# A change to a kernel

A Trainium2 kernel in raw Bass. Each change is traced through the code before it is run; then its result is given, and at the end why.

## The inputs

The reference program's inputs, by name, type and shape:

~~~text
L0_attn_x: float32 [2, 1024, 512]
L0_attn_Wq: float32 [512, 512]
L0_attn_bq: float32 [512]
L0_attn_Wk: float32 [128, 512]
L0_attn_bk: float32 [128]
L0_attn_Wv: float32 [128, 512]
L0_attn_bv: float32 [128]
L0_attn_Wo: float32 [512, 512]
L0_attn_bo: float32 [512]
L0_ffn_gate_w: float32 [1408, 512]
L0_ffn_up_w: float32 [1408, 512]
L0_ffn_down_w: float32 [512, 1408]
L0_ffn_gate_s: float32 [1408]
L0_ffn_up_s: float32 [1408]
L0_ffn_down_s: float32 [512]
~~~

## The kernel

This version passes the check below. Parts that the changes do not touch are left out, as marked.

~~~python
import itertools
from contextlib import ExitStack
import numpy as np
import concourse.bass as bass
import concourse.mybir as mybir
F32 = mybir.dt.float32
F32R = mybir.dt.float32r
BF16 = mybir.dt.bfloat16
ALU = mybir.AluOpType
ACT = mybir.ActivationFunctionType
AX = mybir.AxisListType
B, T, D = 2, 1024, 512
NKV, HD, F = 8, 16, 1408
KT = D // 128
FI = F // 128
NG = B * NKV
LEAD = 4
NP_ = 8
QPART = (0, 1, 0)
KPART = (0, 0, 1)
KEPT = 6
NC_ = 16 * len(KPART)
class Count:
    def __init__(self, sem):
        self.sem, self.v, self.after = sem, 0, {}
    def next(self, key=None, n=1):
        self.v += n
        self.after[key] = self.v
        return self.sem, n
    def at(self, key=None):
        return self.sem, self.after.get(key, 1)
# ... lines 32 to 34 left out
    def wait_ge(self, sem, value):
        if value > self.passed.get(sem, 0):
            self.passed[sem] = value
            self.e.wait_ge(sem, value)
class Blank:
    def __getattr__(self, name):
        return lambda *a, **k: self
    def __enter__(self):
        return self
    def __exit__(self, *a):
        return False
# ... lines 46 to 52 stand in the diff
    tscr = nc.dram_tensor("tscr", [3, 512, 512], F32, kind="Internal").ap()
    rscr = nc.dram_tensor("rscr", [8, 8, 1024], F32, kind="Internal").ap()
    with ExitStack() as ctx:
        def sb(name, shape, dt=F32):
            return ctx.enter_context(nc.sbuf_tensor(name, shape, dt))
        base_wo = 32 * ((nc.sbuf_base + 31) // 32)
        wo = sb("wo", [128, KT, 512])
# ... lines 60 to 62 left out
        ds = sb("ds", [128, 512])
        bv = sb("bv", [128, 128])
        bqk = sb("bqk", [128, 5])
        gs = sb("gs", [128, FI])
        us = sb("us", [128, FI])
# ... lines 68 to 81 left out
        A = sb("A", [128, 17152])
        wqk = A[:, 0:2560].rearrange("p (m k c) -> p m k c", m=5, k=KT)
        wv = A[:, 2560:3072].rearrange("p (k c) -> p k c", k=KT)
        xT = A[:, 3072:7168].rearrange("p (h k t) -> p h k t", h=2, k=KT)
        cosT = A[:, 7168:8192]
        sinT = A[:, 8192:9216]
# ... lines 88 to 96 stand in the diff
        Bn = sb("Bn", [128, NB_])
        def at(name, off, shape, dt=F32):
            return nc.alloc_sbuf_tensor_at(name, shape, dt, offset=base + off)
        sel = at("sel", base_a - base + 4 * 14720, [128, 6, 128], F32R)
# ... lines 101 to 118 left out
        Qt, Kt = [], []
# ... lines 120 to 125 left out
        Vflat = Bn[:, o:o + 2208]
# ... lines 127 to 136 left out
        PSA = ctx.enter_context(nc.psum_tensor("PSA", [128, 4, 512], F32))
        PS2 = ctx.enter_context(nc.psum_tensor("PS2", [128, 3, 512], F32))
        PV = ctx.enter_context(nc.psum_tensor("PV", [128, 512], F32))
# ... lines 140 to 163 left out
        def bank(i):
            return PS2[:, i, :] if i < 3 else PV[:, :]
        def cols_of(i, h):
            return [t[:, 512 * h:512 * h + 512] for t in (qraw[i], qrots[i], cosT, sinT)]
# ... lines 168 to 170 left out
        def count(name):
            counts.append(Count(ctx.enter_context(nc.semaphore(name))))
            return counts[-1]
        def counts_of(name, keys):
# ... lines 175 to 181 stand in the diff
        swapped_in = counts_of("swapped_in", range(2))
        rows_in = counts_of("rows_in", range(3))
        max_in = counts_of("max_in", range(3))
        max_out = counts_of("max_out", range(2))
        num_out = counts_of("num_out", range(2))
        num_in = counts_of("num_in", range(2))
        den_in, rec_out, rec_in = count("den_in"), count("rec_out"), count("rec_in")
        x1_out = counts_of("x1_out", range(1, 4))
# ... lines 190 to 196 stand in the diff
        act_ev, act_hi, act_pick = count("act_ev"), count("act_hi"), count("act_pick")
        act_split, act_exp, act_pv = count("act_split"), count("act_exp"), count("act_pv")
# ... lines 199 to 205 stand in the diff
        pool_ms = count("pool_ms")
        pool_one, pool_cs, pool_rope = count("pool_one"), count("pool_cs"), count("pool_rope")
        pool_split, pool_xb, pool_at = count("pool_split"), count("pool_xb"), count("pool_at")
        pool_low, pool_ve, pool_add = count("pool_low"), count("pool_ve"), count("pool_add")
# ... lines 210 to 212 left out
        stream = [(n, qt, g) for n in range(NG) for qh in range(2) for qt in range(4 * qh, 4 * qh + 4)
# ... lines 214 to 227 left out
        x_at = {(part // 2, 8 * (part % 2)): (0, part) for part in range(4)}
        x_at.update({(2 + part // 2, 5 + 8 * (part % 2)): (1, part) for part in range(4)})
        ffn_at, low_at = {}, {}
        for i in range(FI):
            ffn_at.setdefault(divmod(11 * 16 + 5 + 8 * (i // 2) + 3 * (i % 2), 16), []).append(i)
            low_at.setdefault(divmod(11 * 16 + 4 + 8 * (1, 1, 2, 3, 3, 4, 4, 5, 5, 6, 7)[i], 16), []).append(i)
# ... lines 234 to 248 stand in the diff
        for c in range(4 * SPLIT):
            for p in range(len(pieces(c))):
                score_bank[c, p] = len(score_bank) % 3
        oldest = len(score_bank)
        last_ring = [oldest % 3, (oldest + 1) % 3, (oldest + 2) % 3, 4, 5]
        for i, (u, g) in enumerate(itertools.product(range(SPLIT, U), crosswise)):
# ... lines 255 to 282 left out
        def gate_bank(x, q, j):
            if x and q == 2:
                return PS2[:, score_bank[4 * U - 3 + j, 0], :]
            return PSA[:, 2 * ffn_slots(x)[q] + j, :]
        def fill_series():
            return {u: 2 for u in range(U - 8, U)}
        def steps_done(u):
# ... lines 290 to 297 stand in the diff
            def product(ps, b, m, h, k, first, last, done=None):
                if b == 0 and m in (0, 4):
                    w.wait_ge(*landed[f"wq{m}"].at())
                    w.wait_ge(*landed[f"xT{h}{k}"].at())
                    pairs = [(wqk[:, m, k, :], xT[:, h, k, :])]
                elif b == 0:
                    w.wait_ge(*pool_split.at(("x0", h, k)))
                    w.wait_ge(*pool_split.at(("w0", m)))
                    pairs = [(v[m][:, k, :], t[4 * h + k][:, :]) for v, t in ((wh0, xh0), (wl0, xh0), (wh0, xl0))]
                else:
                    w.wait_ge(*pool_split.at(("x", h)))
                    w.wait_ge(*pool_split.at(("w", m)))
                    hi, lo = xh[4 * h + k][:, :], xl[:, h, k, :]
                    pairs = [(wh[m][:, k, :], hi), (wl[m][:, k, :], hi), (wh[m][:, k, :], lo)]
                for i, (v, t) in enumerate(pairs):
                    end = i == len(pairs) - 1
                    op = e.matmul(ps, v, t, start=first and i == 0, stop=last and end)
                    if end and done:
                        op.then_inc(*done)
            def fill(i, h, *ks):
# ... lines 318 to 327 stand in the diff
                c = slice(512 * h, 512 * h + 512)
                e.matmul(ps, sel[:, m0, :], hi_r[i][:, c], start=True, stop=False)
                e.matmul(ps, sel[:, m0 + 1, :], lo_r[i][:, c], start=False, stop=True).then_inc(
                    *pe_pick.next((i, h, m0)))
            def project_half(j, h, i, ks):
                b, m = jobs[j]
                clear(bank_free[i])
                for k in ks:
                    done = pe_proj.next((b, m, h)) if k == KT - 1 else None
                    product(bank(i), b, m, h, k, k == 0, k == KT - 1, done)
                if ks[-1] == KT - 1:
                    bank_free[i] = act_ev.at((b, m, h))
            def value_rows(b, t, i):
                h = t // 4
                w.wait_ge(*landed["wv"].at())
                if b == 0:
                    for k in range(KT):
                        w.wait_ge(*landed[f"xT{h}{k}"].at())
                else:
                    w.wait_ge(*landed[f"xTb{h}"].at())
                clear(bank_free[i])
                c = slice(128 * (t % 4), 128 * (t % 4) + 128)
                for k in range(KT):
                    op = e.matmul(bank(i)[:, c], xT[:, h, k, c], wv[:, k, :], start=(k == 0), stop=(k == KT - 1))
                if t % 4 == 3:
                    op.then_inc(*pe_val.next((b, h)))
                    bank_free[i] = dve_val.at((b, h))
            def maxima_half(j):
# ... lines 356 to 358 left out
                n, qt, g = stream[k]
                s = slot_of(k)
                clear(first_half_free[s] if h == 0 and first_half_free[s] else slot_free[s])
                if h == 0:
                    if n == 0:
                        for point in first_rows[qt // 4]:
                            w.wait_ge(*point)
# ... lines 366 to 372 stand in the diff
                if h == 1:
                    op.then_inc(*pe_max.next(k))
                    slot_free[s] = dve_max[s].at(k)
                    first_half_free[s] = dve_max[s].at((k, 0)) if by_halves(k) else None
            def scores(u, g, p=0):
                n, v = divmod(u, 16)
                qh, kt = divmod(v, 8)
# ... lines 380 to 383 left out
                if n == 0:
                    for point in first_rows[qh]:
                        w.wait_ge(*point)
# ... lines 387 to 389 left out
                e.matmul(score_tile(i)[:, cols], Kt[n % 3][rows, 128 * kt:128 * kt + 128],
                         Qt[n % 3][rows, g % 2, 512 * qh + cols.start:512 * qh + cols.stop], start=True, stop=True).then_inc(
# ... lines 392 to 410 left out
            def out_project(x, b, t2, banks, frees):
                for j in range(2):
                    t = 2 * t2 + j
                    ps = banks[j]
                    clear(frees[j])
                    c = slice(128 * t, 128 * t + 128)
                    for k in range(KT):
                        if b == 0:
                            w.wait_ge(*pool_split.at(("at", k)))
                            w.wait_ge(*pool_split.at(("wo", k)))
# ... lines 421 to 427 left out
                        else:
                            w.wait_ge(*landed["wo2"].at())
# ... lines 430 to 435 left out
            def flag_sum():
# ... lines 437 to 440 left out
                e.matmul(slot_pair(s)[0:1, 0, 0:1], lowb[:, :], ones[:, :], start=True, stop=True).then_inc(*pe_flag.next())
                slot_free[s], first_half_free[s] = dve_flag.at("flag"), None
            def turn_rows(x, tb, pair):
                s = ffn_slots(x)["turn", 2 * tb + pair]
                ps = slot_pair(s)
# ... lines 446 to 448 left out
                w.wait_ge(*landed["id"].at())
# ... lines 450 to 503 left out
            def feed_forward(x):
# ... lines 505 to 541 left out
                        down(x, q - 1)
                rows = range(stays(x), 4 * FI)
                order = [(t, q) for t in range(2) for q in rows[:-1]] + [(t, 4 * FI - 1) for t in range(2)]
                for t, q in order + [(t, q) for t in (2, 3) for q in rows]:
# ... lines 546 to 600 stand in the diff
                    for h, i in enumerate(pair):
                        project_half(project_at[at_u], h, i, (0, 1, 2, 3))
                if at_u == values_at:
                    for t in range(8):
                        value_rows(1, t, pair[t // 4])
# ... lines 606 to 631 left out
            w.passed, bank_free[:], slot_free[:] = start
            with e.Else():
                feed_forward(False)
        def scalar(e):
# ... lines 636 to 647 stand in the diff
            def place(dst, src, point, key):
                w.wait_ge(*point)
                e.copy(dst, src).then_inc(*act_pick.next(key))
            def round_w(m):
                w.wait_ge(*landed[f"wq{m}"].at())
                e.copy(wh0[m][:, :, :], wqk[:, m]).then_inc(*act_split.next(("w0", m)))
            def round_x(*js):
                for j in js:
                    h, k = divmod(j, KT)
                    w.wait_ge(*landed[f"xT{h}{k}"].at())
                    e.copy(xh0[j][:, :], xT[:, h, k, :]).then_inc(*act_split.next(("x0", h, k)))
            def evacuate_raw(j, h, i):
                b, m = jobs[j]
                w.wait_ge(*pe_proj.at((b, m, h)))
                w.wait_ge(*landed["bqk"].at())
                if j < 2:
                    w.wait_ge(*parts_out[j].at((0, (4, 0)[j])))
                    w.wait_ge(*pe_pick.at(((0, 1, 0), (1, 1, 4))[j]))
                else:
                    w.wait_ge(*parts_out[j % 2].at(jobs[j - 2]))
                e.activation(qraw[j % 2][:, 512 * h:512 * h + 512], bank(i), ACT.Identity, bias=bqk[:, m:m + 1]).then_inc(
                    *act_ev.next((b, m, h)))
            def round_half(j, h):
                c = slice(512 * h, 512 * h + 512)
                w.wait_ge(*pool_rope.at((j, "rope")))
                e.copy(qrots[j % 2][:, c].bitcast(F32R), qraw[j % 2][:, c]).then_inc(*act_hi.next((j, h)))
# ... lines 674 to 681 left out
            def finish(u):
                if u % 8 == 7:
# ... lines 684 to 687 left out
                    e.copy(pvs[h % 2], PV[:, :]).then_inc(*act_pv.next(h))
            def turn_rows(x, tb, pair):
# ... lines 690 to 695 left out
                for j in range(2):
                    c0 = 256 * pair + 128 * j
                    e.copy(x1Tf[tb % 2][:, :, c0:c0 + 128],
                           PSA[:, 2 * s + j, :].rearrange("p (k c) -> p k c", k=KT)).then_inc(
# ... lines 700 to 704 left out
            def gate(x, q):
                i = q % FI
                w.wait_ge(*pe_gate.at((x, q)))
                w.wait_ge(*landed["gs"].at())
# ... lines 709 to 711 left out
                e.activation(sg[q % 2], gate_bank(x, q, 0), ACT.Silu, scale=gs[:, i:i + 1]).then_inc(
                    *act_silu.next((x, q)))
            def round_h(q):
# ... lines 715 to 723 left out
                e.copy(h_parts(q)[0][:, :], sg[q % 2]).then_inc(*act_h.next(q))
            def round_x1(tb, *ks):
                for k in ks:
                    w.wait_ge(*x1_in[tb].at())
                    hi, lo = x1Tx[tb % 2]
                    e.copy(hi[:, k, :], lo[:, k, :].bitcast(F32)).then_inc(*act_x.next(("x", tb, k)))
            def round_rows(k):
# ... lines 731 to 734 left out
                e.copy(ath1[k][:, :], AT[(4 + k) % 6]).then_inc(*act_parts.next(("rows", k)))
            def round_out(k):
                w.wait_ge(*landed["wo3"].at())
# ... lines 738 to 740 left out
                e.copy(woh1[k][:, :], wo[:, k, :]).then_inc(*act_parts.next(("out", k)))
            def feed_forward(x):
# ... lines 743 to 761 left out
                for q in range(2, 4 * FI):
# ... lines 763 to 765 left out
                    if q in (8, 9, 19, 20, 30, 31):
                        first = 2 * (q in (9, 20, 31))
                        round_x1(1 + (q >= 19) + (q >= 30), first, first + 1)
# ... lines 769 to 771 left out
                        round_rows(2)
                        round_rows(3)
                    if 12 <= q < 12 + KT:
# ... lines 775 to 807 stand in the diff
                    exponent(u, g)
                    if g == 2 and at_u in project_at:
                        for h, i in enumerate(free_banks(u)):
                            evacuate_raw(project_at[at_u], h, i)
# ... lines 812 to 823 left out
            w.passed = passed
            with e.Else():
                feed_forward(False)
# ... lines 827 to 840 stand in the diff
                e.tensor_tensor(lo_r[i][:, c], cols_of(i, h)[0], hi_r[i][:, c].bitcast(F32), ALU.subtract).then_inc(
                    *dve_lo.next((i, h)))
            def place(dst, src, point, key):
                w.wait_ge(*point)
                e.tensor_copy(dst, src).then_inc(*dve_pick.next(key))
            def add_values(b, h, i):
                w.wait_ge(*pe_val.at((b, h)))
                w.wait_ge(*landed["bv"].at())
                w.wait_ge(*pool_one.at())
                e.tensor_tensor(
                    Vp[:, b, 4 * h:4 * h + 4, :, 0:HD], bank(i).rearrange("p (t v c) -> p t v c", t=4, v=NKV),
                    bv[:, :].rearrange("p (o v c) -> p o v c", o=1, v=NKV).to_broadcast([128, 4, NKV, HD]),
                    ALU.add).then_inc(*dve_val.next((b, h)))
            def maximum(k, halves=(0, 1)):
# ... lines 855 to 857 left out
                g, qt = stream[k][2], stream[k][1]
# ... lines 859 to 861 left out
                if by_halves(k):
                    for h in halves:
                        w.wait_ge(*pe_max.at((k, 0) if h == 0 else k))
                        col = nmx[:, hh % 2, c0 + 16 * (h == 0):c0 + 16 * (h == 0) + 1]
                        e.tensor_reduce(col, slot_pair(s)[:, h, :], AX.X, ALU.max, negate=True).then_inc(
                            *dve_max[s].next((k, 0) if h == 0 else k))
                else:
                    w.wait_ge(*pe_max.at(k))
# ... lines 870 to 876 stand in the diff
                if k % 16 == 0 and k > 16 and apart(hh - 1):
# ... lines 878 to 889 stand in the diff
                w.wait_ge(*dve_ms.at(("high", hh)))
                e.tensor_tensor(msp[:, 16:32], top, msp[:, 0:16].bitcast(F32), ALU.subtract).then_inc(
                    *dve_ms.next(("low", hh)))
            def turn_max(hh):
# ... lines 894 to 896 left out
                e.transpose(mrow[:, hh % 2, :], msp[:, :].bitcast(F32)).then_inc(*dve_ms.next(("turn", hh)))
# ... lines 898 to 902 left out
            def measure_rows(src, points, key):
                for point in points + before_ln:
                    w.wait_ge(*point)
# ... lines 906 to 910 left out
            def scale_rows(rows, key, done, done_key):
                w.wait_ge(*pool_ve.at(("pow", key)))
                for j, row in enumerate(rows):
                    e.tensor_scalar(row, row, mv[:, j, 0:1], ve[:, 1, j:j + 1], ALU.subtract, ALU.mult).then_inc(
# ... lines 915 to 922 left out
            def add_rows(x, b, t2, banks):
                for j, row in enumerate(rows_of(b, t2)):
                    w.wait_ge(*pe_out.at((x, b, 2 * t2 + j)))
                    w.wait_ge(*pool_xb.at((b, 7)))
                    e.tensor_tensor(row, row, banks[j], ALU.add).then_inc(*dve_y.next((x, b, 2 * t2 + j)))
            def turn_rows(tb, pair):
                s = ffn_slots(True)["turn", 2 * tb + pair]
                w.wait_ge(*pe_score.at(64 * (NG - 1) - 1))
                for j in range(2):
# ... lines 932 to 935 left out
                    e.tensor_copy(hi, src).then_inc(*dve_x.next(("copy", tb, pair, j)))
                    w.wait_ge(*dve_x.at(("copy", tb, pair, j)))
                    e.tensor_tensor(lo, src, hi.bitcast(F32), ALU.subtract).then_inc(*dve_x.next(("turn", tb, pair)))
            def turn_blocks(b, t2, y, *points):
                w.wait_ge(*dve_x1.at((b == 1, b, t2)))
                for point in points:
                    w.wait_ge(*point)
# ... lines 943 to 945 left out
            def gate(x, q):
                i = q % FI
                w.wait_ge(*act_silu.at((x, q)))
                w.wait_ge(*landed["us"].at())
# ... lines 950 to 955 left out
                e.scalar_tensor_tensor(out=out, in0=gate_bank(x, q, 1), scalar=us[:, i:i + 1], in1=sg[q % 2],
                                       op0=ALU.mult, op1=ALU.mult).then_inc(*dve_gate.next((x, q)))
# ... lines 958 to 962 left out
            def low_h(q):
# ... lines 964 to 973 left out
                e.tensor_tensor(lo[:, :], sg[q % 2], hi[:, :].bitcast(F32), ALU.subtract).then_inc(*dve_h.next((True, q)))
# ... lines 975 to 989 left out
            def scale_down(x, tb):
# ... lines 991 to 996 left out
                for t in range(4):
                    if tb >= 1:
                        w.wait_ge(*out_out[t // 2].at((x, tb - 1)))
                    e.tensor_tensor(zz(x, t), bank(t), ds[:, :], ALU.mult).then_inc(*dve_z.next((x, "scale", tb, t)))
            def add_x1(x, tb):
                for t in range(4):
                    w.wait_ge(*dve_z.at((x, "scale", tb, t)))
                    e.tensor_tensor(zz(x, t), zz(x, t), x1[tb // 2][:, 4 * (tb % 2) + t, :], ALU.add).then_inc(
                        *dve_z.next((x, "add", tb)))
                measure_rows([zz(x, t) for t in range(4)], [dve_z.at((x, "add", tb))], (x, "z", tb))
            def last_scale(x, t):
                w.wait_ge(*pe_down.at((x, "last", t)))
                w.wait_ge(*out_out[t // 2].at((x, 2)))
                e.tensor_tensor(zz(x, t), bank(t), ds[:, :], ALU.mult).then_inc(*dve_z.next((x, "scale", 3, t)))
                if t == 3:
                    w.wait_ge(*dve_z.at((x, "scale", 3, t)))
                    e.tensor_tensor(zz(x, t), zz(x, t), x1[1][:, 4 + t, :], ALU.add).then_inc(*dve_z.next((x, "last", t)))
# ... lines 1014 to 1018 left out
            def last_rows(x, t):
                w.wait_ge(*pool_ve.at((x, "pow", t)))
                e.tensor_scalar(zz(x, t), zz(x, t), mv[:, t, 0:1], ve[:, 1, t:t + 1], ALU.subtract,
                                ALU.mult).then_inc(*dve_out.next((x, 3, t)))
            def feed_forward(x):
# ... lines 1024 to 1039 left out
                for q in range(2 if x else 0, 4 * FI):
# ... lines 1041 to 1049 left out
                    if x and q in (8, 9, 19, 20, 30, 31):
                        first = 2 * (q in (9, 20, 31))
# ... lines 1052 to 1073 left out
                w.wait_ge(*landed["ds"].at())
                for point in before_ln:
                    w.wait_ge(*point)
# ... lines 1077 to 1085 left out
                for t in range(1, 4):
                    last_rows(x, t)
            for i in range(3):
                for p in (32, 96):
# ... lines 1090 to 1101 stand in the diff
            steps = itertools.count()
# ... lines 1103 to 1110 stand in the diff
                k = next(steps)
                if at_u in norm_at or at_u in out_at or at_u == values_at:
                    maximum(k, (0,))
                    if at_u in norm_at:
# ... lines 1115 to 1138 left out
            for c, v in zip(counts, v0):
                c.v = v
            w.passed, before_ln[:] = passed, ln0
            with e.Else():
# ... lines 1143 to 1153 stand in the diff
                    *pool_split.next(("w0", m)))
            def low_x(*js):
                for j in js:
                    h, k = divmod(j, KT)
                    w.wait_ge(*act_split.at(("x0", h, k)))
                    e.tensor_tensor(xl0[j][:, :], xT[:, h, k, :], xh0[j][:, :].bitcast(F32), ALU.subtract).then_inc(
# ... lines 1160 to 1166 stand in the diff
                e.tensor_tensor(msp[:, 16:32], top, msp[:, 0:16].bitcast(F32), ALU.subtract).then_inc(
                    *pool_ms.next(("low", hh)))
            def rope(j):
                b, m = jobs[j]
                raw, qrot = qraw[j % 2], qrots[j % 2]
                w.wait_ge(*act_ev.at((b, m, 1)))
                w.wait_ge(*swapped_in[j % 2].at(j))
                for h in range(2):
                    w.wait_ge(*landed[f"cos{h}"].at())
                    w.wait_ge(*landed[f"sin{h}"].at())
                e.tensor_tensor(raw, raw, cosT, ALU.mult).then_inc(*pool_rope.next((j, "cos")))
                e.tensor_tensor(qrot, qrot, sinT, ALU.mult).then_inc(*pool_rope.next((j, "sin")))
                w.wait_ge(*pool_rope.at((j, "sin")))
                e.tensor_tensor(raw, raw, qrot, ALU.add).then_inc(*pool_rope.next((j, "rope")))
            def low_half(j, h):
                raw, qrot = (t[j % 2][:, 512 * h:512 * h + 512] for t in (qraw, qrots))
                w.wait_ge(*act_hi.at((j, h)))
                e.tensor_tensor(raw, raw, qrot, ALU.subtract).then_inc(*pool_rope.next((j, h)))
            def split(src, hi, lo, key):
                e.tensor_copy(hi, src).then_inc(*pool_split.next(("hi", key)))
                w.wait_ge(*pool_split.at(("hi", key)))
                e.tensor_tensor(lo, src, hi.bitcast(F32), ALU.subtract).then_inc(*pool_split.next(key))
            def split_x(h, u):
                w.wait_ge(*landed[f"xTb{h}"].at())
# ... lines 1191 to 1194 left out
            def split_w(m, u):
                w.wait_ge(*landed[f"wq{m}"].at())
                w.wait_ge(*(pe_first.at(((0 if m == 4 else 1), 1)) if m in (0, 4) else pe_proj.at((0, m, 1))))
# ... lines 1198 to 1206 left out
            def split_wo(k, u):
                w.wait_ge(*landed["wo"].at())
# ... lines 1209 to 1211 left out
            def add_bo(b, u):
                w.wait_ge(*landed["bo"].at())
                w.wait_ge(*pe_pv.at(u - 1))
                for t in range(8):
                    w.wait_ge(*landed[f"x{b}{t // 2}"].at())
                    e.tensor_tensor(x1[b][:, t, :], x1[b][:, t, :], bo, ALU.add).then_inc(*pool_xb.next((b, t)))
            def divide(kc):
                w.wait_ge(*rec_in.at(kc))
                w.wait_ge(*num_in[kc % 2].at(kc))
                e.tensor_tensor(AT[kc % 6], AT[kc % 6], RB, ALU.mult).then_inc(*pool_at.next(kc))
            def add_low(i, u):
                low = wf[:, i].rearrange("p j c -> p (j c)").bitcast(mybir.dt.uint16).rearrange(
                    "p (j c two) -> p j c two", j=3, two=2)
                w.wait_ge(*landed[f"wf{i}"].at())
# ... lines 1226 to 1228 left out
                for j in range(3):
# ... lines 1230 to 1233 left out
                    e.tensor_copy(lowf, low[:, j, :, 0]).then_inc(*pool_low.next(("part", i, j)))
                    w.wait_ge(*pool_low.at(("part", i, j)))
                    e.tensor_tensor(lowsum, lowsum, lowf, ALU.add).then_inc(*pool_low.next((i, j)))
            def spread_of(n, key):
                w.wait_ge(*dve_st.at(("aggr", key)))
                w.wait_ge(*dve_const.at())
                e.tensor_scalar(ve[:, 0, 0:n], mv[:, 0:n, 1], 1e-5, None, ALU.add).then_inc(*pool_ve.next(("eps", key)))
                w.wait_ge(*pool_ve.at(("eps", key)))
                e.tensor_tensor(ve[:, 1, 0:n], ve[:, 0, 0:n], half[:, 0:n], ALU.pow).then_inc(*pool_ve.next(("pow", key)))
            def last_add(x, t):
                w.wait_ge(*dve_z.at((x, "scale", 3, t)))
                e.tensor_tensor(zz(x, t), zz(x, t), x1[1][:, 4 + t, :], ALU.add).then_inc(*pool_add.next((x, "last", t)))
            def last_spread(x, t):
                w.wait_ge(*dve_st.at((x, "aggr", t)))
                e.tensor_scalar(ve[:, 0, t:t + 1], mv[:, t, 1:2], 1e-5, None, ALU.add).then_inc(
# ... lines 1249 to 1252 left out
            def feed_forward(x):
# ... lines 1254 to 1264 left out
                last_add(x, 1)
                last_spread(x, 0)
                last_add(x, 2)
                last_spread(x, 1)
# ... lines 1269 to 1292 stand in the diff
            rope(0)
            for u in range(SPLIT):
                at_u = divmod(u, 16)
                if at_u in norm_at:
# ... lines 1297 to 1303 left out
                if at_u in rope_end:
                    j, what = rope_end[at_u]
                    if what == "rope":
                        w.wait_ge(*dve_ms.at(("turn", steps_done(u) // 16 - 1)))
# ... lines 1308 to 1338 left out
        def sync(e):
            w = Once(e)
            def load(dst, src, name):
                e.dma_start(dst, src).then_inc(*landed[name].next(n=16))
# ... lines 1343 to 1352 left out
            def swap_halves(j):
                b, m = jobs[j]
                w.wait_ge(*act_ev.at((b, m, 1)))
                raw, qrot = qraw[j % 2], qrots[j % 2]
                e.dma_start(qrot[0:64, :], raw[64:128, :]).then_inc(*swapped_in[j % 2].next(j, 16))
                e.dma_start(qrot[64:128, :], raw[0:64, :]).then_inc(*swapped_in[j % 2].next(j, 16))
# ... lines 1359 to 1362 left out
            def gather(n):
# ... lines 1364 to 1371 left out
                for p in (0, 64):
                    for j in range(3):
                        e.dma_start(Kt[i][p + 16 * j:p + 16 * j + 16, :].bitcast(F32), ks[KPART[j]]).then_inc(
                            *rows_in[i].next(n, 16))
                w.wait_ge(*parts_of(b, kv // 2))
                for p in (0, 64):
                    h = h0 + p // 32
                    for j in range(3):
                        e.dma_start(Qt[i][p + 16 * j:p + 16 * j + 16, :, :].bitcast(F32), qs[QPART[j], :, h:h + 2, :]).then_inc(
# ... lines 1381 to 1432 left out
            def read_blocks(tb, *points):
# ... lines 1434 to 1437 left out
                for g in range(4):
                    dst = x1Tx[tb % 2][1][32 * g:32 * g + 32, :, :].bitcast(F32).rearrange("p k (a j) -> p k a j", j=32)
# ... lines 1440 to 1520 left out
            for u in range(SPLIT):
# ... lines 1522 to 1541 left out
                if at_u in x_at:
                    b, part = x_at[at_u]
# ... lines 1544 to 1590 left out
def select_rows():
    sel = np.zeros((128, 6, 128), np.float32)
# ... lines 1593 to 1600 left out
def kernel(**inputs):
# ... lines 1602 to 1607 left out
    bqk = np.concatenate([g["L0_attn_bq"].reshape(4, 128)[:, perm], g["L0_attn_bk"][perm][None]])
# ... lines 1609 to 1611 left out
    cos, sin = np.cos(ang).astype(np.float32), np.sin(ang).astype(np.float32)
# ... lines 1613 to 1615 left out
    arrays = {
# ... lines 1617 to 1623 left out
        "bo": rows(g["L0_attn_bo"]),
        "wf": np.stack([wgu(g["L0_ffn_gate_w"]), wgu(g["L0_ffn_up_w"]),
                        g["L0_ffn_down_w"].reshape(D, FI, 128).transpose(2, 1, 0)], 2),
        "gs": g["L0_ffn_gate_s"].reshape(FI, 128).T,
        "us": g["L0_ffn_up_s"].reshape(FI, 128).T,
        "ds": rows(g["L0_ffn_down_s"]),
# ... lines 1630 to 1636 stand in the diff
    nc = bacc.Bacc("TRN2", target_bir_lowering=False, num_devices=1)
    args = [nc.dram_tensor(k, v.shape, mybir.dt.from_np(v.dtype), kind="ExternalInput").ap()
            for k, v in arrays.items()]
# ... lines 1640 to 1643 left out
~~~

## The check

Each version is built for the chip and then run in the instruction-level simulator with its race detector on. The run must end, and the outputs must be finite and agree with the reference within bounds. A version can fail by a data race, a semaphore race, a deadlock, NaN or inf, wrong values, a read of memory that it has not written, or a refusal by the build. The simulator fills memory that was never written with NaN and refuses most reads of bytes that still belong to an earlier tile.

## Change 1, to the kernel above

~~~diff
--- before.py
+++ after.py
@@ -46,7 +46,7 @@
     def __lt__(self, other):
         return True
 def post_ln_layer(nc, xT_d, x_d, wqk_d, wv_d, bqk_d, bv_d, wo_d, bo_d, wf_d, gs_d, us_d, ds_d,
-                  cos_d, sin_d, id_d, sw_d, sel_d, out_d):
+                  cos_d, sin_d, id_d, sel_d, out_d):
     mscr = nc.dram_tensor("mscr", [2, 2, 4, 512], F32, kind="Internal").ap()
     pscr = nc.dram_tensor("pscr", [2 * 5, 2, 128, 1024], F32, kind="Internal").ap()
     vscr = nc.dram_tensor("vscr", [8, 256, 1024], F32, kind="Internal").ap()
@@ -88,9 +88,7 @@
         qraw = [A[:, 9216 + 1024 * i:10240 + 1024 * i] for i in range(2)]
         qrots = [A[:, 11264 + 1024 * i:12288 + 1024 * i] for i in range(2)]
         bo = A[:, 13312:13824]
-        swap = A[:, 13824:13952]
         sel_in = A[:, 13952:14720]
-        rcos = [A[:, 15488 + 512 * i:16000 + 512 * i] for i in range(3)]
         wf = A[:, 0:16896].rearrange("p (i j c) -> p i j c", i=FI, j=3)
         NB_ = 9216 + 512 * NP_ + 2208 + 1024 + 6144 + 1024
         base = nc.sbuf_base
@@ -175,7 +173,7 @@
             return {k: count(f"{name}{k}") for k in keys}
         landed = counts_of("l_", (
             [f"xT{h}{k}" for h in range(2) for k in range(KT)] + [f"wq{m}" for m in range(5)]
-            + ["bqk", "swap", "sel", "sin0", "cos0", "sin1", "cos1", "wv", "bv", "id", "wo", "bo", "ds", "gs", "us"]
+            + ["bqk", "sel", "sin0", "cos0", "sin1", "cos1", "wv", "bv", "id", "wo", "bo", "ds", "gs", "us"]
             + [f"x{b}{part}" for b in range(B) for part in range(4)] + ["xTb0", "xTb1"]
             + [f"wf{i}" for i in range(FI)] + ["wo2", "wo3"]))
         parts_out = counts_of("parts_out", range(2))
@@ -190,7 +188,7 @@
         x1_in = counts_of("x1_in", range(1, 4))
         out_out = counts_of("out_out", range(2))
         wr_in = {(i, p): count(f"wr_in{i}_{p}") for i in range(FI) for p in range(2)}
-        pe_first, pe_swap, pe_pick = count("pe_first"), count("pe_swap"), count("pe_pick")
+        pe_first, pe_pick = count("pe_first"), count("pe_pick")
         pe_proj, pe_val, pe_max = count("pe_proj"), count("pe_val"), count("pe_max")
         pe_score, pe_pv, pe_out = count("pe_score"), count("pe_pv"), count("pe_out")
         pe_flag, pe_turn, pe_gate, pe_down = count("pe_flag"), count("pe_turn"), count("pe_gate"), count("pe_down")
@@ -199,7 +197,7 @@
         act_silu, act_h, act_x, act_parts = count("act_silu"), count("act_h"), count("act_x"), count("act_parts")
         dve_const, dve_rope, dve_lo, dve_pick = count("dve_const"), count("dve_rope"), count("dve_lo"), count("dve_pick")
         dve_val, dve_ms, dve_rec = count("dve_val"), count("dve_ms"), count("dve_rec")
-        dve_max = counts_of("dve_max", range(2))
+        dve_max = counts_of("dve_max", range(3))
         dve_y, dve_st, dve_x1, dve_flag = count("dve_y"), count("dve_st"), count("dve_x1"), count("dve_flag")
         dve_gate, dve_h, dve_x, dve_z = count("dve_gate"), count("dve_h"), count("dve_x"), count("dve_z")
         dve_out, dve_turn, dve_parts = count("dve_out"), count("dve_turn"), count("dve_parts")
@@ -234,15 +232,23 @@
         before_flag = 508
         crosswise = (0, 2, 1, 3)
         def slot_of(k):
-            return (k + (k >= before_flag)) % 2
+            return k % 3 if k <= 20 else (k + (k >= before_flag)) % 2
         def by_halves(k):
-            return stream[k][2] < 2
+            return k >= 32 and stream[k][2] < 2
+        def last_steps(hh):
+            return sorted({slot_of(k): k for k in range(16 * hh, 16 * hh + 16)}.values())
+        def joined(hh):
+            return hh >= 2
         def apart(hh):
             return 1 <= hh < 2 * NG - 1
         def low_max(hh):
             return (pool_ms if apart(hh) else dve_ms).at(("low", hh))
+        def whole(hh):
+            if joined(hh):
+                return [dve_ms.at(("join", hh))]
+            return [dve_max[slot_of(k)].at(k) for k in last_steps(hh)]
         def slot_pair(s):
-            return PSA[:, 2 * s:2 * s + 2, :]
+            return PSA[:, 2 * s:2 * s + 2, :] if s < 2 else PS2[:, 0:2, :]
         def pieces(c):
             return [slice(0, 128), slice(128, 512)] if c % 8 == 7 and c < 4 * SPLIT else [slice(0, 512)]
         score_bank = {}
@@ -290,8 +296,8 @@
             return min(2 * LEAD + 16 + 2 * (u + 1), len(stream))
         def tensor(e):
             w = Once(e)
-            bank_free, slot_free = [None] * 6, [None] * 2
-            first_half_free = [None] * 2
+            bank_free, slot_free = [None] * 6, [None] * 3
+            first_half_free = [None] * 3
             def clear(point):
                 if point:
                     w.wait_ge(*point)
@@ -318,10 +324,6 @@
                 for k in ks:
                     done = pe_first.next((i, h)) if k == KT - 1 else None
                     product(PSA[:, 2 * i + h, :], 0, (4, 0)[i], h, k, k == 0, k == KT - 1, done)
-            def swap_pairs(i, h, ps):
-                w.wait_ge(*act_ev.at(("first", i, h)))
-                w.wait_ge(*landed["swap"].at())
-                e.matmul(ps, swap, cols_of(i, h)[0], start=True, stop=True).then_inc(*pe_swap.next((i, h)))
             def pick(i, h, m0, ps, point):
                 w.wait_ge(*point)
                 w.wait_ge(*act_pick.at("sel"))
@@ -366,7 +368,7 @@
                     else:
                         w.wait_ge(*rows_in[n % 3].at(n))
                 p = 64 * (g // 2)
-                op = e.matmul(PSA[:, 2 * s + h, :], Qt[n % 3][p:p + NC_, g % 2, 128 * qt:128 * qt + 128],
+                op = e.matmul(slot_pair(s)[:, h, :], Qt[n % 3][p:p + NC_, g % 2, 128 * qt:128 * qt + 128],
                               Kt[n % 3][p:p + NC_, 512 * h:512 * h + 512], start=True, stop=True)
                 if h == 0 and by_halves(k):
                     op.then_inc(*pe_max.next((k, 0)))
@@ -546,55 +548,42 @@
                     down_tile(x, q, t, pe_down.next((x, "last", t)) if q == 4 * FI - 1 else None)
             w.wait_ge(*pool_one.at())
             e.matmul(PV[:, :], Vflat[:, 0:128], Vflat[:, 0:512], start=True, stop=True)
+            e.matmul(PV[:, 0:256], Vflat[:, 0:128], Vflat[:, 0:256], start=True, stop=True)
             fill(0, 0, 0, 1, 2, 3)
-            fill(1, 0, 0, 1)
-            swap_pairs(0, 0, bank(0))
-            fill(1, 0, 2, 3)
-            fill(0, 1, 0, 1)
-            swap_pairs(1, 0, bank(2))
-            fill(0, 1, 2, 3)
+            fill(1, 0, 0, 1, 2, 3)
+            fill(0, 1, 0, 1, 2, 3)
+            fill(1, 1, 0)
             pick(0, 0, 0, PSA[:, 0, :], dve_lo.at((0, 0)))
-            fill(1, 1, 0)
-            swap_pairs(0, 1, bank(1))
+            fill(1, 1, 1, 2, 3)
             for a in range(2):
                 pick(1, 0, 2 + 2 * a, bank(2 * a), dve_lo.at((1, 0)))
-            fill(1, 1, 1, 2, 3)
             pick(0, 1, 0, PSA[:, 1, :], dve_lo.at((0, 1)))
-            bank_free[0:3] = [act_pick.at(("q", 0, 0)), dve_rope.at((0, 1)), dve_pick.at(("q", 0, 1))]
             first_rows = [[act_pick.at(("k", 1)), dve_pick.at(("k", 1)), act_pick.at(("q", 0, 0)), dve_pick.at(("q", 0, 1))],
                           [act_pick.at(("q", 1, 0)), act_pick.at(("q", 1, 1))]]
+            for t in range(2):
+                value_rows(0, t, 3)
             w.wait_ge(*act_pick.at(("k", 1)))
             w.wait_ge(*dve_pick.at(("k", 1)))
             w.wait_ge(*act_ev.at(("first", 1, 1)))
+            bank_free[2] = dve_pick.at(("q", 0, 1))
             halves = itertools.count()
             def advance(times):
                 for _ in range(times):
                     maxima_half(next(halves))
-            advance(4)
-            swap_pairs(1, 1, bank(3))
-            value_rows(0, 0, 0)
-            for k in range(7):
+            first_jobs = itertools.product(range(2), range(2), range(KT))
+            for k in range(8 + LEAD):
                 advance(4)
+                for t in range(3 * k + 2, 3 * k + 5) if k < 2 else ():
+                    value_rows(0, t, (3, 2)[t // 4])
                 if k == 4:
                     for a, i in ((0, 2), (1, 3)):
+                        clear(bank_free[i])
                         pick(1, 1, 2 + 2 * a, bank(i), pool_cs.at("lo"))
                         bank_free[i] = act_pick.at(("q", 1, a))
-                if k < 4:
-                    value_rows(0, 2 * k + 1, (2 * k + 1) // 4)
-                    if 2 * k + 2 < 8:
-                        value_rows(0, 2 * k + 2, (2 * k + 2) // 4)
-                else:
-                    h, k0 = divmod(2 * (k - 4), 4)
-                    project_half(0, h, (2, 3)[h], (k0, k0 + 1))
-            for k in range(LEAD):
-                advance(4)
-                if k == 0:
-                    project_half(0, 1, 3, (2, 3))
-                    project_half(1, 0, 0, (0,))
-                elif k == 1:
-                    project_half(1, 0, 0, (1, 2, 3))
-                else:
-                    project_half(1, 1, 3, ((0, 1), (2, 3))[k - 2])
+                for _ in range(0 if k in (0, 1, 4, 11) else 2):
+                    j, h, part = next(first_jobs)
+                    project_half(j, h, (3, 2)[h], (part,))
+            bank_free[0] = bank_free[1] = dve_max[2].at(20)
             def background(u):
                 at_u, pair = divmod(u, 16), free_banks(u)
                 if at_u in project_at:
@@ -636,12 +625,16 @@
             w = Once(e)
             def load(dst, src, name):
                 e.dma_start(dst, src).then_inc(*landed[name].next(n=16))
-            def evacuate(i, h):
-                w.wait_ge(*pe_first.at((i, h)))
+            def evacuate_last():
+                raw, qrot, _, _ = cols_of(1, 1)
+                w.wait_ge(*pe_first.at((1, 1)))
                 w.wait_ge(*landed["bqk"].at())
-                m = (4, 0)[i]
-                e.activation(cols_of(i, h)[0], PSA[:, 2 * i + h, :], ACT.Identity, bias=bqk[:, m:m + 1]).then_inc(
-                    *act_ev.next(("first", i, h)))
+                e.activation(raw, PSA[:, 3, :], ACT.Identity, bias=bqk[:, 0:1]).then_inc(*act_ev.next(("first", 1, 1)))
+            def swap_last():
+                raw, qrot, _, _ = cols_of(1, 1)
+                w.wait_ge(*act_ev.at(("first", 1, 1)))
+                for p in (0, 64):
+                    e.copy(qrot[64 - p:128 - p, :], raw[p:p + 64, :]).then_inc(*act_ev.next("swapped"))
             def round_first(i, h, point):
                 w.wait_ge(*point)
                 e.copy(hi_r[i][:, 512 * h:512 * h + 512], cols_of(i, h)[0]).then_inc(*act_hi.next(("first", i, h)))
@@ -775,33 +768,30 @@
                         round_out(q - 12)
             load(wqk[:, 4], wqk_d[:, 4], "wq4")
             load(bqk[:, :], bqk_d, "bqk")
-            load(swap, sw_d, "swap")
             load(sel_in.rearrange("p (m c) -> p m c", m=6), sel_d, "sel")
-            evacuate(0, 0)
+            round_x(0, 1, 2, 3)
             w.wait_ge(*landed["sel"].at())
             e.copy(sel[:, :, :], sel_in.rearrange("p (m c) -> p m c", m=6)).then_inc(*act_pick.next("sel"))
+            round_x(4, 5, 6, 7)
             round_first(0, 0, dve_rope.at((0, 0)))
-            evacuate(1, 0)
-            evacuate(0, 1)
+            round_first(1, 0, dve_rope.at((1, 0)))
+            round_w(1)
             place(Kt[0][0:NC_, 0:512], PSA[0:NC_, 0, :], pe_pick.at((0, 0, 0)), ("k", 0))
-            round_first(1, 0, dve_rope.at((1, 0)))
+            place(Kt[0][64:64 + NC_, 0:512], PSA[64:64 + NC_, 0, :], pe_pick.at((0, 0, 0)), ("k", 0))
             round_first(0, 1, dve_rope.at((0, 1)))
+            evacuate_last()
             place(Qt[0][:, 0, 0:512], bank(0), pe_pick.at((1, 0, 2)), ("q", 0, 0))
-            evacuate(1, 1)
             place(Kt[0][0:NC_, 512:1024], PSA[0:NC_, 1, :], pe_pick.at((0, 1, 0)), ("k", 1))
-            round_w(1)
-            round_x(0, 1)
-            w.wait_ge(*pe_swap.at((1, 1)))
-            e.copy(cols_of(1, 1)[1], PV[:, :]).then_inc(*act_ev.next("swapped"))
+            swap_last()
+            round_w(2)
             round_first(1, 1, pool_cs.at("rope"))
-            round_x(2, 3, 4, 5, 6, 7)
-            round_w(2)
             round_w(3)
-            for a, i in ((0, 2), (1, 3)):
-                place(Qt[0][:, a, 512:1024], bank(i), pe_pick.at((1, 1, 2 + 2 * a)), ("q", 1, a))
-            for j in range(2):
-                for h in range(2):
-                    evacuate_raw(j, h, ((2, 3), (0, 3))[j][h])
+            place(Qt[0][:, 0, 512:1024], bank(2), pe_pick.at((1, 1, 2)), ("q", 1, 0))
+            evacuate_raw(0, 0, 3)
+            place(Qt[0][:, 1, 512:1024], bank(3), pe_pick.at((1, 1, 4)), ("q", 1, 1))
+            evacuate_raw(0, 1, 2)
+            evacuate_raw(1, 0, 3)
+            evacuate_raw(1, 1, 2)
             for u in range(SPLIT):
                 at_u = divmod(u, 16)
                 for g in range(4):
@@ -827,14 +817,21 @@
         def vector(e):
             w = Once(e)
             before_ln = []
-            def turn_pairs(i, h, ps, rc):
-                raw, qrot, _, sin = cols_of(i, h)
-                w.wait_ge(*pe_swap.at((i, h)))
+            def turn_pairs(i, h):
+                raw, qrot, cos, sin = cols_of(i, h)
+                ps, m = PSA[:, 2 * i + h, :], (4, 0)[i]
+                w.wait_ge(*pe_first.at((i, h)))
+                w.wait_ge(*landed["bqk"].at())
                 w.wait_ge(*landed[f"sin{h}"].at())
-                e.tensor_tensor(qrot, ps, sin, ALU.mult).then_inc(*dve_rope.next(("swap", i, h)))
-                w.wait_ge(*dve_rope.at(("swap", i, h)))
-                w.wait_ge(*pool_cs.at((i, h)))
-                e.tensor_tensor(raw, rc, qrot, ALU.add).then_inc(*dve_rope.next((i, h)))
+                w.wait_ge(*landed[f"cos{h}"].at())
+                for p in (0, 64):
+                    e.scalar_tensor_tensor(out=qrot[64 - p:128 - p, :], in0=ps[p:p + 64, :], scalar=bqk[p:p + 64, m:m + 1],
+                                           in1=sin[p:p + 64, :], op0=ALU.add, op1=ALU.mult).then_inc(
+                        *dve_rope.next(("swap", i, h)))
+                e.scalar_tensor_tensor(out=raw, in0=ps, scalar=bqk[:, m:m + 1], in1=cos, op0=ALU.add, op1=ALU.mult).then_inc(
+                    *dve_rope.next(("cos", i, h)))
+                w.wait_ge(*dve_rope.at(("cos", i, h)))
+                e.tensor_tensor(raw, raw, qrot, ALU.subtract).then_inc(*dve_rope.next((i, h)))
             def low_first(i, h):
                 c = slice(512 * h, 512 * h + 512)
                 w.wait_ge(*act_hi.at(("first", i, h)))
@@ -870,7 +867,8 @@
                     e.tensor_reduce(nmx[:, hh % 2, c0:c0 + 1], slot_pair(s), AX.XY, ALU.max, negate=True).then_inc(
                         *dve_max[s].next(k))
                 if 1 in halves and k % 16 == 15:
-                    join_max(hh)
+                    if joined(hh):
+                        join_max(hh)
                     if not apart(hh):
                         split_max(hh)
                         turn_max(hh)
@@ -878,12 +876,13 @@
                     turn_max(hh - 1)
             def join_max(hh):
                 top, rest = nmx[:, hh % 2, 0:16], nmx[:, hh % 2, 16:24]
-                for k in (16 * hh + 14, 16 * hh + 15):
+                for k in last_steps(hh):
                     w.wait_ge(*dve_max[slot_of(k)].at(k))
                 e.tensor_tensor(top[:, 0:8], top[:, 0:8], rest, ALU.min).then_inc(*dve_ms.next(("join", hh)))
             def split_max(hh):
                 top = nmx[:, hh % 2, 0:16]
-                w.wait_ge(*dve_ms.at(("join", hh)))
+                for point in whole(hh):
+                    w.wait_ge(*point)
                 if hh >= 1:
                     w.wait_ge(*dve_ms.at(("turn", hh - 1)))
                 e.tensor_copy(msp[:, 0:16], top).then_inc(*dve_ms.next(("high", hh)))
@@ -1090,12 +1089,11 @@
                     e.memset(Kt[i][p:p + 18, :].bitcast(F32), 1.0).then_inc(*dve_const.next())
             e.memset(ones[:, :], 1.0).then_inc(*dve_const.next())
             e.memset(half[:, :], -0.5).then_inc(*dve_const.next())
-            turn_pairs(0, 0, bank(0), rcos[0])
+            turn_pairs(0, 0)
+            turn_pairs(1, 0)
             low_first(0, 0)
-            turn_pairs(1, 0, bank(2), rcos[2])
-            place(Kt[0][64:64 + NC_, 0:512], PSA[64:64 + NC_, 0, :], pe_pick.at((0, 0, 0)), ("k", 0))
+            turn_pairs(0, 1)
             low_first(1, 0)
-            turn_pairs(0, 1, bank(1), rcos[1])
             low_first(0, 1)
             place(Qt[0][:, 1, 0:512], bank(2), pe_pick.at((1, 0, 4)), ("q", 0, 1))
             place(Kt[0][64:64 + NC_, 512:1024], PSA[64:64 + NC_, 1, :], pe_pick.at((0, 1, 0)), ("k", 1))
@@ -1103,8 +1101,8 @@
             for k in range(8 + LEAD):
                 maximum(next(steps))
                 maximum(next(steps))
-                if k in (2, 4):
-                    add_values(0, k // 4, k // 4)
+                if k in (1, 3):
+                    add_values(0, k // 2, (3, 2)[k // 2])
             for u in range(SPLIT):
                 at_u = divmod(u, 16)
                 maximum(next(steps))
@@ -1143,11 +1141,6 @@
                 feed_forward(False)
         def gpsimd(e):
             w = Once(e)
-            def cosines(i, h, dst):
-                raw, _, cos, _ = cols_of(i, h)
-                w.wait_ge(*act_ev.at(("first", i, h)))
-                w.wait_ge(*landed[f"cos{h}"].at())
-                e.tensor_tensor(dst, raw, cos, ALU.mult).then_inc(*pool_cs.next((i, h)))
             def low_w(m):
                 w.wait_ge(*act_split.at(("w0", m)))
                 e.tensor_tensor(wl0[m][:, :, :], wqk[:, m], wh0[m][:, :, :].bitcast(F32), ALU.subtract).then_inc(
@@ -1160,7 +1153,8 @@
                         *pool_split.next(("x0", h, k)))
             def split_max(hh):
                 top = nmx[:, hh % 2, 0:16]
-                w.wait_ge(*dve_ms.at(("join", hh)))
+                for point in whole(hh):
+                    w.wait_ge(*point)
                 w.wait_ge(*dve_ms.at(("turn", hh - 1)))
                 e.tensor_copy(msp[:, 0:16], top).then_inc(*pool_ms.next(("high", hh)))
                 w.wait_ge(*pool_ms.at(("high", hh)))
@@ -1269,24 +1263,23 @@
                 last_spread(x, 2)
                 last_spread(x, 3)
             e.memset(Vflat, 1.0).then_inc(*pool_one.next())
-            cosines(0, 0, rcos[0])
-            cosines(1, 0, rcos[2])
-            cosines(0, 1, rcos[1])
+            low_x(0, 1, 2, 3)
             w.wait_ge(*dve_lo.at((0, 1)))
             low_w(1)
-            low_x(0, 1)
+            low_x(4, 5)
             raw, qrot, cos, sin = cols_of(1, 1)
-            w.wait_ge(*pe_swap.at((1, 1)))
             w.wait_ge(*act_ev.at("swapped"))
             w.wait_ge(*landed["sin1"].at())
+            w.wait_ge(*landed["cos1"].at())
             e.tensor_tensor(raw, raw, cos, ALU.mult).then_inc(*pool_cs.next("cos"))
             e.tensor_tensor(qrot, qrot, sin, ALU.mult).then_inc(*pool_cs.next("sin"))
             w.wait_ge(*pool_cs.at("sin"))
             e.tensor_tensor(raw, raw, qrot, ALU.add).then_inc(*pool_cs.next("rope"))
+            low_x(6)
             w.wait_ge(*act_hi.at(("first", 1, 1)))
             e.tensor_tensor(lo_r[1][:, 512:1024], raw, hi_r[1][:, 512:1024].bitcast(F32), ALU.subtract).then_inc(
                 *pool_cs.next("lo"))
-            low_x(2, 3, 4, 5, 6, 7)
+            low_x(7)
             low_w(2)
             low_w(3)
             w.wait_ge(*dve_ms.at(("turn", 0)))
@@ -1630,7 +1623,6 @@
         "cosT": cosT,
         "sinT": sinT,
         "ident": np.eye(128, dtype=np.float32),
-        "swap": np.roll(np.eye(128, dtype=np.float32), 64, 0),
         "sel": select_rows(),
     }
     arrays = {f"in_{k}": np.ascontiguousarray(v) for k, v in arrays.items()}
~~~

### Trace

1. Hunks in order.
- The `swap` array, argument, buffer and `landed` key go, along with `rcos` and `pe_swap`.
- `dve_max` grows to three semaphores.
- `slot_of` gives three slots up to k=20, slot 2 being `PS2[:, 0:2, :]`. `by_halves` starts at 32. `last_steps`, `joined` and `whole` are new.
- Tensor: fills without swaps, values in banks 3 and 2, a new interleave of 12 trips, `bank_free[0]` and `bank_free[1]` set at the end.
- ACT: `round_x` moves earlier, `evacuate_last`/`swap_last` are new, and ACT takes the K rows 64 place.
- DVE: `turn_pairs` reads PSUM directly, `split_max` waits on `whole`, `add_values` moves to k=1 and k=3.
- Pool: `cosines` goes and `low_x` moves earlier.

2. Removed names. `sw_d` sat between `id_d` and `sel_d`, and "swap" sat between "ident" and "sel", so positions still match. No printed line still names `swap`, `pe_swap`, `rcos` or the removed DVE key ("k",0). Users in lines left out cannot be judged.

3. `turn_pairs` operands. in0 is `ps[p:p+64]` in PSUM, in1 is `sin[p:p+64]` and the scalar is `bqk[p:p+64]`, all starting at p. There is one PSUM tensor input and one SBUF tensor input. The Trainium skill's PSUM page allows one PSUM tensor input and its Vector page warns about two SBUF tensor inputs in different quadrants; neither limit is touched, since only the output shifts. Starts are 0 and 64 with 64 partitions. `raw - qrot` starts both inputs at 0.

4. Is the sign right? The first form gave raw[r]cos[r] + raw[s]sin[r], with s the row 64 away. The new form gives raw[r]cos[r] - raw[s]sin[s]. They agree if sin[s] = -sin[r]. Half rotation needs x1cos-x2sin and x2cos+x1sin, and `rope` adds swapped·sin, so the table must carry opposite signs on its halves. The table's own lines are left out; the algebra of `rope` supports it. Bias is added before both multiplications, so it rotates too.

5. Ordering inside `turn_pairs`. `dve_rope` counts swap, swap, cos, final. The wait on ("cos",i,h) is for 3 on the first call, so both swap writes to qrot have landed before the subtract. Final is 4. ACT's `round_first` waits for that, and `low_first` waits on `act_hi`.

6. Are PSUM banks overwritten early? `pick(0,0,0,PSA0)` waits `dve_lo((0,0))`, which follows `act_hi` and `dve_rope((0,0))`: reads of PSA 0 are over. `pick(0,1,0)` into PSA 1 waits `dve_lo((0,1))`. PSA 2's readers finish before `dve_lo((1,0))`, awaited by `pick(1,0,...)`. PSA 3 is read by `evacuate_last`, and PE waits `act_ev("first",1,1)` before the maxima.

7. First use of slot 2. Step 2 writes banks 0 and 1 with `slot_free[2]` None. Bank 0 held pick(1,0,2), read by the ACT place ("q",0,0). Step 0 already waits all of `first_rows[0]`, including `act_pick.at(("q",0,0))`. Bank 1 has no earlier writer now.

8. ACT now writes `Kt[0][64:112, 0:512]`, overlapping DVE's memset of rows 96:114. Its wait is pe_pick(0,0,0), after dve_lo((0,0)), an instruction behind the memsets on the in-order Vector queue; each carries its own completion. The chain orders memset before copy. Readers wait act_pick("k",1), later than both ("k",0) increments on ACT.

9. Banks 2 and 3, by trip. Before the loop t=0,1 go to PV, after the two warm matmuls on the same engine. Trip 0: t=2,3 finish bank 3 (`bank_free[3]=dve_val(0,0)`) and t=4 enters bank 2 after `dve_pick("q",0,1)`. Trip 1: t=5,6,7. Trips 2 and 3: job 0 h0 parts 0 to 3 in bank 3. Trip 4: picks into bank 2 after dve_val(0,1), and into bank 3 after act_ev of job 0 h0. Trips 5,6: job 0 h1, bank 2 after act_pick("q",1,0). Trips 7,8: job 1 h0, bank 3 after act_pick("q",1,1). Trips 9,10: job 1 h1, bank 2 after act_ev. That is 8 trips of 2, exactly the 16 items of `first_jobs`, so `next` never runs out.

10. Does trip 4 deadlock? PE's second pick needs `evacuate_raw(0,0,3)`. ACT issues place from bank 2 (pe_pick (1,1,2), already issued), then that evacuation, then the place from bank 3. The order matches. The evacuation also needs parts_out[0], sync's store of K parts; those parts come from act_hi and dve_lo of i=0. Even if sync stores Q first, pool_cs("lo") needs only `round_first(1,1)`, earlier on ACT. Sync's exact lines are left out.

11. Early chain. DVE: turns (0,0),(1,0), low(0,0), turn(0,1), low(1,0), low(0,1). ACT: hi(0,0), hi(1,0), K place, hi(0,1). PE issues fill(0,1) before any pick, and fill(1,1) completes before pick(1,0). Pool's `low_w(1)` waits `round_w(1)`, placed before hi(0,1). No cycle. PE's trip 2 needs x0 keys 0 to 3 and w0 1, supplied before Pool's wait on "swapped". Trip 5 needs low_x(7), after "lo", whose hi(1,1) is not behind trip 5.

12. `swap_last` reads raw after waiting on its own act_ev. Pool waits "swapped", keyed on the second increment, so value 3 covers both copies before raw is multiplied. The cos1 landing is awaited too.

13. Slots. k=18→0, 19→1, 20→2, 21→1, 22→0: each reuse waits `slot_free`. DVE takes two steps per trip. `add_values(0,0,3)` at k=1 needs PE trip 0; `add_values(0,1,2)` at k=3 needs trip 1. After 24 steps, banks 0 and 1 are marked free at dve_max[2] for k=20, their last reader. How `scores` consults bank_free is left out.

14. Maxima. `last_steps(0)` is 13,14,15; `last_steps(1)` is slot 2→20, 0→30, 1→31. Each slot's own semaphore is awaited. For hh<2 no halves exist, so columns 16:24 are unneeded and the join is skipped. For hh=2, k=32 on, halves resume and join runs. At 496..511 the last are 510 and 511. Could `maximum(k,(0,))` meet k<32 and reduce twice? That needs a special u below 4; those tables are not printed.

15. `xh0` and `xl0` are written earlier than before. Their placement is left out, so an alias with early buffers cannot be excluded. qraw reuse: `evacuate_raw` waits pe_pick (0,1,0) or (1,1,4), each after the low parts are read.

16. Weighing: no printed line gives a fault. The riskiest new access is step 2's write to PS2 banks 0 and 1 with no slot point; `act_pick.at(("q", 0, 0))` in `first_rows[0]` closes it. The remainder is the unseen aliasing of `xh0`/`xl0`, which would show as a race. The forecast is a pass.

Verdict before the run: it passes the check (chance of passing: 80 in 100).

### Result

The version passed the check. It also gave the right result on a Trainium2 chip.

## Why change 1 passed

A near version deadlocked:

~~~text
DeadlockException: Deadlock detected!
simulate(): machine quiescent with 24 timeline(s) still parked — deadlock:
  core 0 I-1115: parked on SemWait { wait: SyncWait { sync_type: semaphore, id: 211, ant_name: Some("act_ev"), wait_mode: sem_ge_imm, wait_value: Some(4), wait_reg: None }, receive_overhead_ns: 29 }
  core 0 I-12146: parked on SemWait { wait: SyncWait { sync_type: semaphore, id: 203, ant_name: Some("pe_max"), wait_mode: sem_ge_imm, wait_value: Some(11), wait_reg: None }, receive_overhead_ns: 7 }
[cut]
~~~

From that version to this one:

~~~diff
--- before.py
+++ after.py
@@ -787,9 +787,10 @@
             round_first(1, 1, pool_cs.at("rope"))
             round_w(3)
-            for a, i in ((0, 2), (1, 3)):
-                place(Qt[0][:, a, 512:1024], bank(i), pe_pick.at((1, 1, 2 + 2 * a)), ("q", 1, a))
-            for j in range(2):
-                for h in range(2):
-                    evacuate_raw(j, h, (3, 2)[h])
+            place(Qt[0][:, 0, 512:1024], bank(2), pe_pick.at((1, 1, 2)), ("q", 1, 0))
+            evacuate_raw(0, 0, 3)
+            place(Qt[0][:, 1, 512:1024], bank(3), pe_pick.at((1, 1, 4)), ("q", 1, 1))
+            evacuate_raw(0, 1, 2)
+            evacuate_raw(1, 0, 3)
+            evacuate_raw(1, 1, 2)
             for u in range(SPLIT):
                 at_u = divmod(u, 16)
~~~

The tightest point is the tensor queue's trip `k == 4`. It picks into bank 2, then must clear bank 3 before the pick for `(1, 1, 4)`. `project_half` left that bank's release as `act_ev.at((b, m, h))` for job 0, half 0. The scalar queue therefore has to run `evacuate_raw(0, 0, 3)` before it waits for the second pick, and this version places that call between the two `place` calls.

The near version issued both places first. The scalar queue then waited on `pe_pick` for `(1, 1, 4)`, while the tensor queue waited on `act_ev` before issuing that pick. The count matches the message: `evacuate_last` gives 1, `swap_last` gives 2 and 3, and `evacuate_raw(0, 0, 3)` gives 4. By then five trips of `advance(4)` have issued 20 halves, or ten finished steps, so the vector queue likely is the one parked on `pe_max` at 11.

The rule comes from the code: each engine meets its waits in the order written. The message reports the deadlock and the wait on `act_ev` at 4, but the part shown does not print the parked scalar wait; that half of the cycle is read from the code. The rest of the chain is open: the second place frees bank 3 for job 1, and each later evacuation follows its own product.

The trace in hindsight. The forecast was right. Step 10 decided it: it named the second pick's need for `evacuate_raw(0, 0, 3)` and the order place, evacuate, place.

Step 11 is false in "Trip 5 needs low_x(7)". Trip 5 takes half 1, parts 0 and 1, which are keys 4 and 5. `low_x(7)` serves part 3, first used in trip 6. The same step is also wrong that trip 2 needs "x0 keys 0 to 3": trip 2 takes half 0, parts 0 and 1, which are keys 0 and 1, and keys 2 and 3 are first used in trip 3. Neither slip changes the conclusion, since Pool issues all of these before its wait on "swapped" except `low_x(6)` and `low_x(7)`, which trip 6 uses.

Steps 2, 4, 10, 13, 14 and 15 rested partly on left-out lines: other users of removed names, the sine table, the sync order, the bank use in `scores`, the special steps, and the placement of `xh0` and `xl0`. The pass leaves no such fault showing in the simulator, and the chip run gave the right result; neither proves the reasons given.

To carry over. When a startup sequence puts several tiles through the same PSUM bank, list each engine's waits in program order, and check that the evacuation which frees a bank stands before any wait on the next write to it.
